# A change to a kernel

A Trainium2 kernel in raw Bass. Each change is traced through the code before it is run; then its result is given, and at the end why.

## The inputs

From the reference program:

~~~python
kernel_name = 'mk_prb_d2_jaxref_r8_e65a12'
~~~

The reference program's inputs, by name, type and shape:

~~~text
L0_attn_hidden_states: float32 [4, 256, 256]
L0_attn_q_a_w: float32 [192, 256]
L0_attn_q_a_ln_w: float32 [192]
L0_attn_q_a_ln_b: float32 [192]
L0_attn_q_b_w: float32 [2048, 192]
L0_attn_q_rope_w: float32 [1024, 192]
L0_attn_kv_a_w: float32 [128, 256]
L0_attn_kv_a_ln_w: float32 [64]
L0_attn_kv_a_ln_b: float32 [64]
L0_attn_kv_b_w: float32 [4096, 64]
L0_attn_o_w: float32 [256, 2048]
L0_ffn_w_norm: float32 [256]
L0_ffn_w_router: float32 [256, 32]
L0_ffn_w_gate: float32 [32, 256, 176]
L0_ffn_w_up: float32 [32, 256, 176]
L0_ffn_w_down: float32 [32, 176, 256]
L0_ffn_sw_gate: float32 [256, 704]
L0_ffn_sw_up: float32 [256, 704]
L0_ffn_sw_down: float32 [704, 256]
L0_ffn_w_shared_gate: float32 [256, 1]
L1_attn_Wq: float32 [256, 256]
L1_attn_Wk: float32 [256, 256]
L1_attn_Wv: float32 [256, 256]
L1_attn_Wo: float32 [256, 256]
L1_attn_o_norm_w: float32 [16]
L1_ffn_Wg: float32 [8, 256]
L1_ffn_W1: float32 [896, 256]
L1_ffn_W2: float32 [256, 896]
L1_ffn_W3: float32 [896, 256]
L1_ffn_A1: float32 [8, 32, 256]
L1_ffn_B1: float32 [8, 896, 32]
L1_ffn_A2: float32 [8, 32, 896]
L1_ffn_B2: float32 [8, 256, 32]
L1_ffn_A3: float32 [8, 32, 256]
L1_ffn_B3: float32 [8, 896, 32]
~~~

## The kernel

This version passes the check below. Parts that the changes do not touch are left out, as marked.

~~~python
from contextlib import ExitStack
import numpy as np
import concourse.bass as bass
from concourse import mybir
F32 = mybir.dt.float32
BF16 = mybir.dt.bfloat16
U32 = mybir.dt.uint32
ALU = mybir.AluOpType
ACT = mybir.ActivationFunctionType
AX = mybir.AxisListType
P = 128
B, S, D = 4, 256, 256
TOK = B * S
NT = TOK // P
QT = S // P
KD = D // P
# ... lines 17 to 20 left out
E0, TOPK0, F0, FS, CAP = 32, 4, 176, 704, 128
FH = F0 // 2
NF = -(-FS // P)
SETS = 2
# ... lines 25 to 30 left out
assert EPP * LOOPED == E0 - 2
# ... lines 32 to 48 left out
CF, CF_N = columns([("ident", P), ("q_even", S), ("q_odd", S), ("q_sin", S), ("k_cos", QT * DR), ("k_sin", QT * DR),
                    ("iota", E0), ("cos1", QT * D1), ("sin1", QT * D1), ("keep", QT * H1 * NB),
# ... lines 51 to 57 left out
def tables():
# ... lines 59 to 80 left out
    put("iota", np.tile(np.arange(E0), (P, 1)))
# ... lines 82 to 105 left out
def lay_out(a):
# ... lines 107 to 113 left out
    out = {"x": f["L0_attn_hidden_states"].reshape(TOK, D)}
# ... lines 115 to 128 left out
    out["w_route"] = tiles(np.concatenate([f["L0_ffn_w_router"], f["L0_ffn_w_shared_gate"],
                                           np.zeros((D, P - E0 - 1), np.float32)], 1))
# ... lines 131 to 134 left out
    out["w_gate_up"] = gu.reshape(E0, KD, P, 2 * F0).transpose(0, 2, 1, 3)
    out["w_down"] = f["L0_ffn_w_down"].reshape(E0, 2, FH, D).transpose(0, 2, 1, 3)
# ... lines 137 to 146 left out
class Strip:
    def __init__(self, whole, at, n):
        self.whole, self.at, self.end = whole, at, at + n
    def take(self, *shape):
        n = int(np.prod(shape))
        assert self.at + n <= self.end, "the strip is full"
        ap = self.whole[:, self.at:self.at + n]
        self.at += n
        if len(shape) == 2:
            return ap.rearrange("p (a b) -> p a b", b=shape[1])
        if len(shape) == 3:
            return ap.rearrange("p (a b c) -> p a b c", b=shape[1], c=shape[2])
        return ap
    def take_b(self, *shape):
        n = int(np.prod(shape))
        ap = self.take(n // 2).bitcast(BF16)
        if len(shape) == 2:
            return ap.rearrange("p (a b) -> p a b", b=shape[1])
        if len(shape) == 3:
            return ap.rearrange("p (a b c) -> p a b c", b=shape[1], c=shape[2])
        return ap
def along(ap, *dims):
    for at, n in dims:
        ap = ap.unsqueeze(at)
        shape = list(ap.shape)
        shape[at] = n
        ap = ap.broadcast_to(shape)
    return ap
def at_least(eng, sem, n):
    if not isinstance(n, int) or n > 0:
        eng.wait_ge(sem, n)
def program(nc, t, y):
    ctx = ExitStack()
    with ctx:
        def sem(name):
            return ctx.enter_context(nc.semaphore(name))
        sb = ctx.enter_context(nc.sbuf_tensor("sb", [P, SB_COLS], F32))
        cb = ctx.enter_context(nc.sbuf_tensor("cb", [P, CB_N], BF16))
        bank = [ctx.enter_context(nc.psum_tensor(f"bank{i}", [P, 512], F32)) for i in range(8)]
        whole = Strip(sb, 0, SB_COLS)
        cf = whole.take(CF_N)
        rows = whole.take(BC_N)
        acc = whole.take(NT, D)
        small = whole.take(SMALL)
        region1 = whole.take(4 * NT * D)
        region2 = whole.take(17920)
        region3 = whole.take(8448)
        region4 = whole.take(9728)
        def strip(region):
            return Strip(region, 0, region.shape[1])
# ... lines 197 to 209 left out
        sm = Strip(small, 0, SMALL)
        stats = sm.take(NT, 6)
        mv = sm.take(NT, 2)
        var, sd, rstd = sm.take(NT), sm.take(NT), sm.take(NT)
        ms, sd2, rrms = sm.take(NT), sm.take(NT), sm.take(NT)
        lat_stats, lat_mv = sm.take(2 * NT, 6), sm.take(2 * NT, 2)
        lat_var, lat_sd, lat_rstd = sm.take(2 * NT), sm.take(2 * NT), sm.take(2 * NT)
        gate_z, gate_e, gate1, gate = sm.take(NT), sm.take(NT), sm.take(NT), sm.take(NT)
        weight4 = sm.take(NT * TOPK0)
        dest = sm.take(NT * TOPK0).bitcast(U32)
        source = sm.take(NT * TOPK0).bitcast(U32)
        row_min = sm.take(4, QT)
        row_sum = sm.take(4, QT)
        row_inv = sm.take(4, QT)
        r1 = strip(region1)
        xn, xnT = r1.take(NT, D), r1.take(KD, TOK)
        x2, x2T = r1.take(NT, D), r1.take(KD, TOK)
        picked = strip(region1).take(NT * TOPK0, D)
        r2 = strip(region2)
        lat = r2.take(NT, LATW)
        w_lat = r2.take(KD, LATW)
        w_route = r2.take(KD, P)
        sw_up = r2.take(KD, 2 * NF * P)
        sw_down = r2.take(NF, D)
        hT = r2.take(NF, TOK)
        sgate, sup = r2.take(2, CH), r2.take(2, CH)
        zeros = small[:, SMALL - D:SMALL]
        r2 = strip(region2)
        qb = [r2.take(2, TOK) for _ in range(2)]
        q_tmp = r2.take(CH)
        probs = r2.take(4, QT, S)
        probsT = r2.take(2, QT, S)
        ctxT = r2.take(PAIRS, TOK)
        w_vo = r2.take(PAIRS, D)
        r3 = strip(region3)
        xe = r3.take(SETS, D)
        w_gu = [r3.take(KD, 2 * F0) for _ in range(SETS)]
        w_dn = [r3.take(2, D) for _ in range(SETS)]
        xeT = [r3.take(KD, P) for _ in range(2)]
        e_act, e_gu, e_hid = r3.take(2, 2, P), r3.take(2, 2, P), r3.take(2, 2, P)
        ye = r3.take(SETS, D)
        r4 = strip(region4)
        w_pair = [r4.take(2 * QL + 2 * 3 * KVL + 2 * D) for _ in range(2)]
        w_q = [w[:, 0:2 * QL].rearrange("p (h n) -> p h n", h=2) for w in w_pair]
        w_vk = [w[:, 2 * QL:2 * QL + 6 * KVL].rearrange("p (h n) -> p h n", h=2) for w in w_pair]
        w_o = [w[:, 2 * QL + 6 * KVL:].rearrange("p (h n) -> p h n", h=2) for w in w_pair]
        w_eff = [r4.take(2, 6 * DR) for _ in range(2)]
        qk = r4.take(4, TOK)
        kv_tok = r4.take(NT, 3 * KVL)
        r4 = strip(region4)
        logit, expo, prob = r4.take(NT, E0), r4.take(NT, E0), r4.take(NT, E0)
        route_max, route_sum, route_inv = r4.take(NT), r4.take(NT), r4.take(NT)
        top, top_at = r4.take(NT, 8), r4.take(NT, 8).bitcast(U32)
        chosen = r4.take(NT, TOPK0)
        onehot = r4.take(NT, TOPK0, E0)
        mask = r4.take(NT, E0)
        maskb = r4.take_b(NT, E0)
        place4, over, clipped = r4.take(NT * TOPK0), r4.take(NT * TOPK0), r4.take(NT * TOPK0)
        dest_f, source_f = r4.take(NT * TOPK0), r4.take(NT * TOPK0)
        assert r4.at <= 2 * 1280 + 2 * 768
        logit1, expo1, prob1 = sm.take(NT, E1), sm.take(NT, E1), sm.take(NT, E1)
        max1, sum1, inv1 = sm.take(NT), sm.take(NT), sm.take(NT)
        top1, top1_at, chosen1 = sm.take(NT, 8), sm.take(NT, 8).bitcast(U32), sm.take(NT, 2)
        share = sm.take(NT, 2)
        bias_g = sm.take(2, QT, HG * NB)
        o_var, o_sd, o_inv = sm.take(NT, H1), sm.take(NT, H1), sm.take(NT, H1)
        assert sm.at <= SMALL - D
        r1 = strip(region1)
        x1T = r1.take(KD, TOK)
        qkT = r1.take(4, TOK)
        v_tok = r1.take(NT, D)
# ... lines 281 to 287 stand in the diff
        phase = r2.at
        r2.take(NT * D)
        qk_tok = r2.take(NT, 2 * D)
        rope_tmp = r2.take(2, 2, 2 * D)
        kmean = r2.take(KD, B, H1 * NB)
        kblock = r2.take(KD, B * NB)
        r2 = Strip(region2, phase, NT * D)
        expert_of = [r2.take_b(NT, ER) for _ in range(2)]
        first_maskT = Strip(region2, phase + 7936, TOK).take_b(2, TOK)
        r2 = Strip(region2, phase, region2.shape[1] - phase)
        q_head = [r2.take(HG, S) for _ in range(2)]
        masked = r2.take(4, 3 * P)
        probs1 = r2.take(4, 3 * P)
        probs1T = r2.take(2, 3 * P)
        r2 = Strip(region2, phase, region2.shape[1] - phase)
        h_first = r2.take(NF1, CH)
        h_both = r2.take(NF1, CH)
        f_act, f_hid = r2.take(2, CH), r2.take(2, CH)
        squares = h_both.rearrange("p f n -> p (f n)")[:, 0:NT * D].rearrange("p (t h d) -> p (t h) d", h=H1, d=D1)
        r3 = strip(region3)
        w_qkvg = r3.take(KD, 3 * D + E1)
        w_o1, a13, w13 = r3.take(KD, D), r3.take(KD, 2 * ER), r3.take(KD, 2 * F1)
        rank = r3.take(NT, H1 * NB)
        share_rep = r3.take(4, P)
        r3 = strip(region3)
        am2, am2_tmp = r3.take(2, CH), r3.take(CH)
        r4 = strip(region4)
        b13 = r4.take(2, 2 * F1)
        second_maskT, step_maskT = r4.take_b(2, TOK), r4.take_b(2, TOK)
        shareT = r4.take(2, TOK)
        o_tok = r4.take(NT, D)
        r4 = strip(region4)
        score_blk = r4.take(NT * H1, NB)
        beats_first = [r4.take_b(QT * H1, NB - d) for d in range(1, NB)]
        beats_rest = [r4.take_b((NT - QT) * H1, NB - d) for d in range(1, NB)]
        assert r4.at <= 2 * 2 * F1
        buf = nc.dram_tensor("expert_in", [E0 * CAP, D], F32).ap()
        res = nc.dram_tensor("expert_out", [E0 * CAP, D], F32).ap()
        x_in = [sem(f"x_in{i}") for i in range(4)]
        cf_in, cb_in, rows_in, lat_in, route_in = (sem(n) for n in ("cf_in", "cb_in", "rows_in", "lat_in", "route_in"))
        up_in, down_in, zero_set, zero_in = (sem(n) for n in ("up_in", "down_in", "zero_set", "zero_in"))
        ln_stats, ln_mv, ln_var, ln_sd, ln_rstd = (sem(n) for n in ("ln_stats", "ln_mv", "ln_var", "ln_sd", "ln_rstd"))
        xn_done, ms_step, ms_var, ms_sd, ms_inv, x2_done = (
            sem(n) for n in ("xn_done", "ms_step", "ms_var", "ms_sd", "ms_inv", "x2_done"))
        acc_done = sem("acc_done")
        turned, turned_out = sem("turned"), sem("turned_out")
        lat_mm, lat_out, logit_mm = sem("lat_mm"), sem("lat_out"), sem("logit_mm")
        lat_st, lat_ag, lat_vr, lat_sdev, lat_rs, lat_norm, lat_scaled, lat_rope, lat_done = (
            sem(n) for n in ("lat_st", "lat_ag", "lat_vr", "lat_sdev", "lat_rs", "lat_norm", "lat_scaled", "lat_rope",
                             "lat_done"))
        pad_set, latT_mm, latT_out = sem("pad_set"), sem("latT_mm"), sem("latT_out")
        rt_max, rt_sub, rt_exp, rt_step, rt_mask, rt_pos, rt_dest = (
# ... lines 340 to 346 stand in the diff
        eb_in = [sem(f"eb_in{s}") for s in range(SETS)]
        y_stored = [sem(f"y_stored{s}") for s in range(SETS)]
        ex_t, ex_tout, ex_g, ex_act, ex_gu, ex_h, ex_done, ex_y = (
            sem(n) for n in ("ex_t", "ex_tout", "ex_g", "ex_act", "ex_gu", "ex_h", "ex_done", "ex_y"))
        pair_in = [sem(f"pair_in{i}") for i in range(2)]
        at_m, at_eff, at_q, at_qrope, at_qe = (sem(n) for n in ("at_m", "at_eff", "at_q", "at_qrope", "at_qe"))
        at_s, at_min, at_exp, at_inv, at_norm, at_t, at_tout, at_pv, at_ctx = (
            sem(n) for n in ("at_s", "at_min", "at_exp", "at_inv", "at_norm", "at_t", "at_tout", "at_pv", "at_ctx"))
        op_mm, op_add = sem("op_mm"), sem("op_add")
        l1_sd = sem("l1_sd")
        w3_in, b13_in, w2_in = sem("w3_in"), sem("b13_in"), sem("w2_in")
        qkv_mm, rope_mul, rope_add, v_out, qkT_mm, qkT_out = (
            sem(n) for n in ("qkv_mm", "rope_mul", "rope_add", "v_out", "qkT_mm", "qkT_out"))
        kmean_set, kmean_done, blk_mm, blk_step = (sem(n) for n in ("kmean_set", "kmean_done", "blk_mm", "blk_step"))
        blk_beats, blk_count, rest_beats, rest_count = (
            sem(n) for n in ("blk_beats", "blk_count", "rest_beats", "rest_count"))
        r1_step, r1_sub, r1_exp, r1_own, r1_share = (sem(n) for n in ("r1_step", "r1_sub", "r1_exp", "r1_own", "r1_share"))
        fill_mm, fill_out, step_mask, low_rank = (sem(n) for n in ("fill_mm", "fill_out", "step_mask", "low_rank"))
        bl_q, bl_bias, bl_s, bl_min, bl_exp, bl_inv, bl_t, bl_tout, bl_v, bl_o = (
            sem(n) for n in ("bl_q", "bl_bias", "bl_s", "bl_min", "bl_exp", "bl_inv", "bl_t", "bl_tout", "bl_v", "bl_o"))
        on_sq, on_step, on_sd, on_done = (sem(n) for n in ("on_sq", "on_step", "on_sd", "on_done"))
        f_mm, f_silu, f_h, f_x, f_x2, f_a2, f_am2, f_down = (
            sem(n) for n in ("f_mm", "f_silu", "f_h", "f_x", "f_x2", "f_a2", "f_am2", "f_down"))
        y_done, stored = sem("y_done"), sem("stored")
        def fills():
            out = [("low", j, h, c) for j in range(2) for h in range(2) for c in range(TOK // CH)]
            out += [("mask", k, h, c) for k in range(2) for h in range(2) for c in range(TOK // CH)]
            return out + [("share", k, 0, c) for k in range(2) for c in range(TOK // CH)]
        def turn_bank(g):
            return g % 4 if g < 8 else (2 if g < 12 else 6) + g % 2
        def uses():
            out = [(0, 0)]
            for f in range(1, NF1):
                out += [(f, 0), (f - 1, 1)]
            return out + [(NF1 - 1, 1)]
        first_heads, rest_heads = slice(0, QT * H1), slice(QT * H1, NT * H1)
        def compare(eng, heads, beats, step):
            for d in range(1, NB):
                eng.tensor_tensor(beats[d - 1], score_blk[:, heads, 0:NB - d], score_blk[:, heads, d:NB], ALU.is_ge)\
                    .then_inc(step, 1)
        def count(eng, heads, beats, step, n):
            ranks = rank.rearrange("p t (h n) -> p (t h) n", n=NB)[:, heads, :]
            for d in range(1, NB):
                eng.tensor_tensor(ranks[:, :, d:NB], ranks[:, :, d:NB], beats[d - 1], ALU.add).then_inc(step, 1)
                eng.wait_ge(step, n + 2 * d - 1)
                eng.tensor_tensor(ranks[:, :, 0:NB - d], ranks[:, :, 0:NB - d], beats[d - 1], ALU.subtract)\
                    .then_inc(step, 1)
                eng.wait_ge(step, n + 2 * d)
        block = ctx.enter_context(nc.Block())
        @block.sync
        def _(sp):
            x_t = t["x"].rearrange("(t p) d -> p t d", p=P)
            for i in range(4):
                sp.dma_start(acc[:, 2 * i:2 * i + 2, :], x_t[:, 2 * i:2 * i + 2, :]).then_inc(x_in[i], 16)
            sp.dma_start(cf, t["consts"]).then_inc(cf_in, 16)
            sp.dma_start(rows, t["rows"]).then_inc(rows_in, 16)
            sp.dma_start(w_lat, t["w_lat"]).then_inc(lat_in, 16)
            sp.dma_start(w_route, t["w_route"]).then_inc(route_in, 16)
            sp.dma_start(cb[:, :], t["consts_b"]).then_inc(cb_in, 16)
            sp.dma_start(sw_up, t["sw_up"]).then_inc(up_in, 16)
            sp.dma_start(sw_down, t["sw_down"]).then_inc(down_in, 16)
            def expert_gate_up(e, s):
                sp.dma_start(w_gu[s], t["w_gate_up"][bass.ds(e, 1)].rearrange("o p k n -> p (o k) n"))\
                    .then_inc(ew_in[s], 16)
            def expert_down(e, s):
                sp.dma_start(w_dn[s][0:FH], t["w_down"][bass.ds(e, 1)].rearrange("o p k n -> p (o k) n"))\
                    .then_inc(ed_in[s], 16)
            def expert_rows(e, s):
                sp.dma_start(xe[:, s, :], buf[bass.ds(e * CAP, CAP), :]).then_inc(eb_in[s], 16)
            for s in range(SETS):
                expert_gate_up(s, s)
                expert_down(s, s)
            sp.wait_ge(zero_set, 1)
            sp.dma_start(buf.rearrange("(r p) d -> p r d", p=P), along(zeros, (1, E0))).then_inc(zero_in, 16)
            def pair_weights(p, i):
                half = [w_eff[i][:, k, :].rearrange("p (g c) -> p g c", g=2)[:, :, DR:3 * DR] for k in range(2)]
                rope = t["w_rope"][bass.ds(p, 1)].rearrange("o l g c -> l (o g) c")
                sp.dma_start(w_pair[i], t["w_pair"][bass.ds(p, 1)].rearrange("o p n -> p (o n)")).then_inc(pair_in[i], 16)
                sp.dma_start(half[0], rope[0:P]).then_inc(pair_in[i], 16)
                sp.dma_start(half[1][0:QL - P], rope[P:QL]).then_inc(pair_in[i], 16)
            sp.wait_ge(rt_dest, 2)
            sp.wait_ge(eff_pad, 2)
            for i in range(2):
                pair_weights(i, i)
            sp.wait_ge(scattered, 16 * NT * TOPK0)
            for s in range(SETS):
                expert_rows(s, s)
            def next_experts(base, odd):
                for j in range(EPP):
                    e, s = base + j, (odd + j) % SETS
                    sp.wait_ge(ex_g, e + 1)
                    expert_rows(e + SETS, s)
                    expert_gate_up(e + SETS, s)
                    sp.wait_ge(ex_done, e + 1)
                    expert_down(e + SETS, s)
            for p in range(2, 4):
                sp.wait_ge(at_q, 6 * (p - 2) + 6)
                pair_weights(p, p % 2)
            next_experts(0, 0)
            with sp.Fori(0, LOOPED // 2 - 1) as i:
                for k in range(2):
                    sp.wait_ge(at_q, 12 * i + 6 * k + 18)
                    pair_weights(2 * i + k + 4, k)
                    next_experts(2 * EPP * i + EPP * (k + 1), (k + 1) % 2)
            next_experts(EPP * (LOOPED - 1), 1)
            sp.wait_ge(ex_y, E0)
            for s in range(SETS):
                sp.wait_ge(y_stored[s], 16 * E0 // SETS)
            for dst, name in ((w_qkvg, "w_qkvg"), (w_o1, "w_o1"), (a13, "a13"), (w13, "w13")):
                sp.dma_start(dst, t[name]).then_inc(w3_in, 16)
            sp.wait_ge(blk_count, 2 * (NB - 1))
            sp.wait_ge(rest_count, 2 * (NB - 1))
            sp.dma_start(b13, t["b13"]).then_inc(b13_in, 16)
            sp.wait_ge(bl_q, GROUPS * HG)
            sp.wait_ge(bl_s, GROUPS * HG)
            for dst, name in ((w2, "w2"), (a2, "a2"), (b2, "b2")):
                sp.dma_start(dst, t[name]).then_inc(w2_in, 16)
            for i in range(NT):
                sp.wait_ge(y_done, i + 1)
                sp.dma_start(y[i * P:(i + 1) * P, :], acc[:, i, :]).then_inc(stored, 16)
            sp.wait_ge(stored, 16 * NT)
        @block.gpsimd
        def _(pool):
            pool.memset(zeros, 0.0).then_inc(zero_set, 1)
            for i in range(NT):
                pool.wait_ge(xn_done, i + 1)
                pool.tensor_tensor(acc[:, i, :], acc[:, i, :], xn[:, i, :], ALU.add).then_inc(acc_done, 1)
            for u in range(2 * NF):
                pool.wait_ge(sh_act, 2 * u + 2)
                pool.tensor_tensor(hT[:, u // 2, (u % 2) * CH:(u % 2 + 1) * CH], sgate[:, u % 2, :], sup[:, u % 2, :],
                                   ALU.mult).then_inc(sh_h, 1)
            pool.wait_ge(rt_dest, 2)
            pool.wait_ge(zero_in, 16)
            for j in range(NT * TOPK0):
                pool.indirect_dma_start(buf[:, :], bass.IndirectOffsetOnAxis(ap=dest[:, j:j + 1], axis=0),
                                        x2[:, j // TOPK0, :], None, bounds_check=E0 * CAP - 1, oob_is_err=False)\
                    .then_inc(scattered, 16)
            pool.sem_inc(ye_free, SETS)
            with pool.Fori(0, E0 // SETS) as i:
                for s in range(SETS):
                    pool.wait_ge(ex_y, SETS * i + s + 1)
# ... lines 488 to 509 stand in the diff
                pool.wait_ge(rope_mul, 3 * i + 3)
                pool.tensor_tensor(qk_tok[:, i, :], rope_tmp[:, i % 2, 0, :], rope_tmp[:, i % 2, 1, :], ALU.add)\
                    .then_inc(rope_add, 1)
            pool.wait_ge(rest_beats, NB - 1)
            count(pool, rest_heads, beats_rest, rest_count, 0)
            pool.wait_ge(fill_out, 16)
            pool.tensor_tensor(step_maskT, second_maskT, first_maskT, ALU.subtract).then_inc(step_mask, 1)
            for j in range(2):
                pool.tensor_tensor(am_first[j], am_step[j], first_maskT, ALU.mult).then_inc(low_rank, 1)
            pool.wait_ge(step_mask, 1)
            for j in range(2):
                pool.wait_ge(low_rank, j + 1)
                pool.tensor_tensor(am_step[j], am_step[j], step_maskT, ALU.mult).then_inc(low_rank, 1)
        @block.scalar
        def _(act):
            act.wait_ge(ln_var, 1)
            act.activation(sd, var, ACT.Sqrt).then_inc(ln_sd, 1)
            act.wait_ge(ms_var, 1)
            act.activation(sd2, ms, ACT.Sqrt).then_inc(ms_sd, 1)
            def turned_copy(g, dst):
                act.wait_ge(turned, g + 1)
                act.activation(dst[:, :, (g % 4) * 2 * P:(g % 4 + 1) * 2 * P],
                               bank[turn_bank(g)][:, :].rearrange("p (k n) -> p k n", k=KD), ACT.Copy)\
                    .then_inc(turned_out, 1)
            for g in range(4):
                turned_copy(g, xnT)
            for i in range(NT):
                act.wait_ge(lat_mm, i + 1)
                act.activation(lat[:, i, :], bank[4 + i % 2][:, 0:LATW], ACT.Copy).then_inc(lat_out, 1)
            for g in range(4, 8):
                turned_copy(g, x2T)
            act.wait_ge(lat_vr, 1)
            act.activation(lat_sd, lat_var, ACT.Sqrt).then_inc(lat_sdev, 1)
            act.wait_ge(rt_sub, 4)
            act.activation(expo, logit, ACT.Exp).then_inc(rt_exp, 1)
            act.activation(gate_e, gate_z, ACT.Exp, scale=-1.0).then_inc(rt_exp, 1)
            for u in range(2 * NF):
                act.wait_ge(sh_mm, u + 1)
                if u >= 2:
                    act.wait_ge(sh_h, u - 1)
                act.activation(sgate[:, u % 2, :], bank[2 * (u % 2)][:, :], ACT.Silu).then_inc(sh_act, 1)
                act.activation(sup[:, u % 2, :], bank[2 * (u % 2) + 1][:, :], ACT.Copy).then_inc(sh_act, 1)
            def expert_tanh(e, s):
                act.wait_ge(ex_g, e + 1)
                act.activation(e_act[0:FH, s], bank[1][0:FH, 0:2 * P].rearrange("p (f n) -> p f n", f=2), ACT.Tanh,
                               scale=0.5).then_inc(ex_act, 1)
            def experts_in(u, base, odd, count=EPP):
                for place in range(3):
                    j = GATES.get((u, place), count)
                    if j < count:
                        expert_tanh(base + j + 1, (odd + j + 1) % 2)
            def unit(p, u):
                g = UNITS * p + u
                copy_probsT(act, g - 3, (u - 3) % 4)
                act.wait_ge(at_min, g + 1)
                at_least(act, at_t, g - 3)
                for q in range(QT):
                    act.activation(probs[:, u % 4, q, :], bank[3 + u % 2][:, q * S:(q + 1) * S], ACT.Exp, scale=-1.0,
                                   bias=row_min[:, u % 4, q:q + 1], accum_out=row_sum[:, u % 4, q:q + 1])\
                        .then_inc(at_exp, 1)
            def copy_probsT(act, g, slot):
                if isinstance(g, int) and g < 0:
                    return
                act.wait_ge(at_t, g + 1)
                at_least(act, at_pv, g - 1)
                act.activation(probsT[:, slot % 2], bank[5 + slot % 2][:, :].rearrange("p (a b) -> p a b", a=QT), ACT.Copy)\
                    .then_inc(at_tout, 1)
            for u in range(UNITS):
                unit(0, u)
            expert_tanh(0, 0)
# ... lines 580 to 584 left out
            for u in range(UNITS):
                unit(PAIRS - 1, u)
                experts_in(u, E0 - 2, 0, 1)
# ... lines 588 to 644 left out
            for c in range(TOK // CH):
# ... lines 646 to 654 left out
        def _(dve):
            for i in range(NT):
                dve.wait_ge(x_in[i // 2], 16)
                dve.bn_stats(stats[:, i, :], acc[:, i, :]).then_inc(ln_stats, 1)
# ... lines 659 to 662 left out
            dve.tensor_scalar(var, mv[:, :, 1], 1e-5, None, ALU.add).then_inc(ln_var, 1)
# ... lines 664 to 667 left out
            for i in range(NT):
                dve.tensor_scalar(xn[:, i, :], acc[:, i, :], mv[:, i, 0:1], rstd[:, i:i + 1], ALU.subtract, ALU.mult)\
# ... lines 670 to 673 left out
                if i == 1:
                    dve.wait_ge(ms_step, 2)
                    dve.tensor_scalar(ms, ms, 1e-6, None, ALU.add).then_inc(ms_var, 1)
# ... lines 677 to 692 left out
            dve.tensor_scalar(lat_var, lat_mv[:, :, 1], 1e-5, None, ALU.add).then_inc(lat_vr, 1)
            scores = [bank[6 + i][:, :].rearrange("p (t n) -> p t n", t=4) for i in range(2)]
            for i in range(2):
                dve.wait_ge(logit_mm, 4 * i + 4)
                dve.tensor_reduce(route_max[:, 4 * i:4 * i + 4], scores[i][:, :, 0:E0], AX.X, ALU.max).then_inc(rt_max, 1)
            for i in range(2):
                dve.wait_ge(rt_max, i + 1)
                dve.tensor_tensor(logit[:, 4 * i:4 * i + 4, :], scores[i][:, :, 0:E0],
                                  along(route_max[:, 4 * i:4 * i + 4], (2, E0)), ALU.subtract).then_inc(rt_sub, 1)
                dve.tensor_copy(gate_z[:, 4 * i:4 * i + 4], scores[i][:, :, E0]).then_inc(rt_sub, 1)
# ... lines 703 to 709 left out
            for q in range(QT):
                for name, a in (("k_cos", QL + KVL), ("k_sin", QL + KVL + DR)):
                    part = lat[:, q::QT, a:a + DR]
                    dve.tensor_tensor(part, part, along(table(name, QT, DR)[:, q, :], (1, B)), ALU.mult)\
                        .then_inc(lat_rope, 1)
            dve.wait_ge(lat_norm, 2 * NT)
            dve.tensor_tensor(lat[:, :, 0:QL + KVL], lat[:, :, 0:QL + KVL], along(row("lat_w"), (1, NT)), ALU.mult)\
                .then_inc(lat_scaled, 1)
            dve.wait_ge(lat_rope, 4)
            dve.tensor_tensor(kv_tok[:, :, KVL:2 * KVL], lat[:, :, QL + KVL:QL + KVL + DR], lat[:, :, QL + KVL + DR:LATW],
                              ALU.add).then_inc(lat_done, 1)
            dve.wait_ge(lat_scaled, 1)
            kv_b = along(row("lat_b")[:, QL:QL + KVL], (1, NT))
            for a in (0, 2 * KVL):
                dve.tensor_tensor(kv_tok[:, :, a:a + KVL], lat[:, :, QL:QL + KVL], kv_b, ALU.add).then_inc(lat_done, 1)
            dve.tensor_tensor(lat[:, :, 0:QL], lat[:, :, 0:QL], along(row("lat_b")[:, 0:QL], (1, NT)), ALU.add)\
                .then_inc(lat_done, 1)
            dve.wait_ge(rt_exp, 2)
            dve.tensor_reduce(route_sum, expo, AX.X, ALU.add).then_inc(rt_step, 1)
            dve.tensor_scalar(gate1, gate_e, 1.0, None, ALU.add).then_inc(rt_step, 1)
# ... lines 730 to 733 left out
            dve.tensor_tensor(prob, expo, along(route_inv, (2, E0)), ALU.mult).then_inc(rt_step, 1)
# ... lines 735 to 741 left out
            dve.tensor_copy(chosen, top_at[:, :, 0:TOPK0]).then_inc(rt_step, 1)
# ... lines 743 to 745 left out
            dve.tensor_tensor(flat, along(table("iota"), (1, NT * TOPK0)), along(chosen_flat, (2, E0)), ALU.is_equal)\
                .then_inc(rt_step, 1)
            dve.wait_ge(rt_step, 7 + 2 * NT)
            dve.tensor_reduce(mask, onehot.rearrange("p t k e -> p t e k"), AX.X, ALU.add).then_inc(rt_step, 1)
# ... lines 750 to 758 left out
            pos = bank[6][:, 0:NT * E0].rearrange("p (t e) -> p t e", e=E0)
            dve.tensor_tensor(onehot, onehot, along(pos, (2, TOPK0)), ALU.mult).then_inc(rt_step, 1)
            n = 9 + 2 * NT
            dve.wait_ge(rt_step, n)
            dve.tensor_reduce(place4, flat, AX.X, ALU.add).then_inc(rt_step, 1)
            dve.wait_ge(rt_step, n + 1)
            dve.tensor_scalar(over, place4, CAP - 0.5, None, ALU.is_gt).then_inc(rt_step, 1)
            dve.tensor_scalar(clipped, place4, CAP - 1.0, None, ALU.min).then_inc(rt_step, 1)
            dve.wait_ge(rt_step, n + 3)
            dve.scalar_tensor_tensor(source_f, chosen_flat, float(CAP), clipped, ALU.mult, ALU.add).then_inc(rt_step, 1)
            dve.scalar_tensor_tensor(weight4.rearrange("p (t k) -> p t k", k=TOPK0),
                                     over.rearrange("p (t k) -> p t k", k=TOPK0), 0.5, top[:, :, 0:TOPK0],
                                     ALU.is_lt, ALU.mult).then_inc(rt_step, 1)
            dve.wait_ge(rt_step, n + 5)
            dve.scalar_tensor_tensor(dest_f, over, 65536.0, source_f, ALU.mult, ALU.add).then_inc(rt_step, 1)
# ... lines 774 to 779 left out
            for i in range(NT):
                dve.wait_ge(sh_down, i + 1)
                dve.wait_ge(acc_done, i + 1)
                dve.scalar_tensor_tensor(acc[:, i, :], bank[i % 4][:, 0:D], gate[:, i:i + 1], acc[:, i, :],
                                         ALU.mult, ALU.add).then_inc(sh_add, 1)
# ... lines 785 to 792 left out
            def hidden(e, s):
                dve.wait_ge(ex_act, e + 1)
                gate_up = bank[1][0:FH, :].rearrange("p (j f n) -> p j f n", j=2, f=2)
                dve.scalar_tensor_tensor(e_gu[0:FH, s], e_act[0:FH, s], 1.0, gate_up[:, 0], ALU.add, ALU.mult)\
# ... lines 797 to 820 left out
                ins.then_inc(at_eff, 1)
            def queries(p, m, i, where):
                c, j = m // 3, m % 3
                half = slice(c * CH, (c + 1) * CH)
                dve.wait_ge(at_q, 6 * p + m + 1)
                at_least(dve, at_s, UNITS * (p - 1))
                at_least(dve, at_qe, 4 * p + 2 * c)
                name, dst = (("q_sin", q_tmp), ("q_even", qb[i][:, 0, half]), ("q_odd", qb[i][:, 1, half]))[j]
                dve.tensor_tensor(dst.rearrange("p (b s) -> p b s", s=S),
                                  where[:, :].rearrange("p (b s) -> p b s", s=S),
                                  along(table(name), (1, CH // S)), ALU.mult).then_inc(at_qrope, 1)
                if j == 2:
                    dve.wait_ge(at_qrope, 6 * p + m + 1)
                    dve.tensor_tensor(qb[i][DR:P, 0, half], qb[i][DR:P, 0, half], q_tmp[DR:P], ALU.add)\
                        .then_inc(at_qe, 1)
                    dve.tensor_tensor(qb[i][0:DR, 1, half], qb[i][0:DR, 1, half], q_tmp[0:DR], ALU.add)\
                        .then_inc(at_qe, 1)
            def minimum(g, u):
                dve.wait_ge(at_s, g + 1)
                at_least(dve, at_exp, 2 * g - 6)
                dve.tensor_reduce(row_min[:, u % 4, :], bank[3 + u % 2][:, :].rearrange("p (q n) -> p q n", q=QT),
                                  AX.X, ALU.min).then_inc(at_min, 1)
            def normalise(g, u):
                dve.wait_ge(at_exp, 2 * g + 2)
                dve.reciprocal(row_inv[:, u % 4, :], row_sum[:, u % 4, :]).then_inc(at_inv, 1)
                dve.wait_ge(at_inv, g + 1)
                for q in range(QT):
                    ins = dve.tensor_scalar(probs[:, u % 4, q, :], probs[:, u % 4, q, :], row_inv[:, u % 4, q:q + 1], None,
                                            ALU.mult)
                ins.then_inc(at_norm, 1)
            def context(g, p, u):
                dve.wait_ge(at_pv, g + 1)
                b, h = u // 2, u % 2
                dve.tensor_copy(ctxT[h * KVL:(h + 1) * KVL, bass.ds(p, 1), b * S:(b + 1) * S],
                                bank[2 + 5 * h][0:KVL, 0:S].unsqueeze(1)).then_inc(at_ctx, 1)
            def pair(p, i, first, last, experts):
                for u in range(UNITS):
                    g = UNITS * p + u
                    minimum(g, u)
                    experts(u, 0)
                    if not (first and u < 4):
                        context(g - 4, p - 1 if u < 4 else p, (u - 4) % UNITS)
                    if not (first and u < 1):
                        normalise(g - 1, u - 1)
                    experts(u, 1)
                    if not last:
                        if u == 0:
                            effective_qk(p + 1, 1 - i)
                        elif u == 1:
                            effective_vo(p + 1, bank[0])
                        else:
                            queries(p + 1, u - 2, 1 - i, bank[0])
                    experts(u, 2)
            def first_expert(u, place):
                if (u, place) == FIRST_ROWS:
                    dve.wait_ge(ex_t, 1)
                    rows_out(0)
                if (u, place) == FIRST_HIDDEN:
                    hidden(0, 0)
            effective_qk(0, 0)
            effective_vo(0, bank[1])
            for m in range(6):
                queries(0, m, 0, bank[m % 2])
            pair(0, 0, True, False, first_expert)
            with dve.Fori(0, LOOPED // 2) as i:
                for k in range(2):
                    pair(2 * i + 1 + k, 1 - k, False, False,
                         lambda u, place: experts_in(u, place, 2 * EPP * i + EPP * k, k))
            pair(PAIRS - 1, 1, False, True, lambda u, place: experts_in(u, place, E0 - 2, 0, 1))
            G = PAIRS * UNITS
# ... lines 891 to 897 stand in the diff
                dve.wait_ge(ln_rstd, i + 2)
# ... lines 899 to 905 stand in the diff
                dve.wait_ge(ln_stats, NT + i + 1)
                dve.bn_aggr(mv[:, i, :], stats[:, i, :]).then_inc(ln_mv, 1)
                if i:
                    normal1(i - 1)
            normal1(NT - 1)
            for i in range(NT):
                dve.wait_ge(qkv_mm, i + 1)
                at_least(dve, rope_add, i - 1)
                src = bank[4 + 2 * (i % 2)][:, :].rearrange("p (h d) -> p h d", d=D1)
                cos_t = table("cos1", QT, D1)[:, i % QT, :]
                sin_t = table("sin1", QT, D1)[:, i % QT, :]
                by_cos = rope_tmp[:, i % 2, 0, :].rearrange("p (h d) -> p h d", d=D1)
                by_sin = rope_tmp[:, i % 2, 1, :].rearrange("p (h d) -> p h d", d=D1)
                half = D1 // 2
                dve.tensor_tensor(by_cos, src, along(cos_t, (1, 2 * H1)), ALU.mult).then_inc(rope_mul, 1)
                dve.tensor_tensor(by_sin[:, :, 0:half], src[:, :, half:D1], along(sin_t[:, 0:half], (1, 2 * H1)), ALU.mult)\
                    .then_inc(rope_mul, 1)
                dve.tensor_tensor(by_sin[:, :, half:D1], src[:, :, 0:half], along(sin_t[:, half:D1], (1, 2 * H1)), ALU.mult)\
                    .then_inc(rope_mul, 1)
            dve.wait_ge(v_out, NT)
            dve.tensor_reduce(max1, logit1, AX.X, ALU.max).then_inc(r1_step, 1)
            dve.wait_ge(r1_step, 1)
            dve.tensor_tensor(logit1, logit1, along(max1, (2, E1)), ALU.subtract).then_inc(r1_sub, 1)
            dve.wait_ge(qkT_out, NT)
            dve.tensor_reduce(kblock, qkT[:, 2:4, :].rearrange("p k (n c) -> p k n c", c=CHUNK), AX.X, ALU.add)\
                .then_inc(kmean_done, 1)
            dve.wait_ge(kmean_done, 1)
            dve.wait_ge(kmean_set, 1)
            for k in range(KD):
                for h in range(HG):
                    at = (k * HG + h) * NB
                    dve.tensor_scalar(kmean[:, k, :, at:at + NB], kblock[:, k, :].rearrange("p (b n) -> p b n", n=NB),
                                      table("head_mean")[:, h:h + 1], None, ALU.mult).then_inc(kmean_done, 1)
            dve.wait_ge(r1_exp, 1)
            dve.tensor_reduce(sum1, expo1, AX.X, ALU.add).then_inc(r1_step, 1)
            dve.wait_ge(r1_step, 2)
            dve.reciprocal(inv1, sum1).then_inc(r1_step, 1)
            dve.wait_ge(r1_step, 3)
            dve.tensor_tensor(prob1, expo1, along(inv1, (2, E1)), ALU.mult).then_inc(r1_step, 1)
            dve.wait_ge(r1_step, 4)
            for i in range(NT):
                dve.max(top1[:, i, :], prob1[:, i, :]).then_inc(r1_step, 1)
            for i in range(NT):
                dve.wait_ge(r1_step, 5 + i)
                dve.max_index(top1_at[:, i, :], top1[:, i, :], prob1[:, i, :]).then_inc(r1_step, 1)
            dve.wait_ge(r1_step, 4 + 2 * NT)
            dve.tensor_copy(chosen1, top1_at[:, :, 0:2]).then_inc(r1_step, 1)
            dve.tensor_tensor(sum1, top1[:, :, 0], top1[:, :, 1], ALU.add).then_inc(r1_step, 1)
            dve.wait_ge(r1_step, 6 + 2 * NT)
            dve.reciprocal(inv1, sum1).then_inc(r1_step, 1)
            g_b = score_blk.rearrange("p (b n) m -> p b (n m)", b=B)
            for i in range(2):
                dve.wait_ge(blk_mm, 4 * i + 4)
                dve.tensor_tensor(g_b[:, 2 * i:2 * i + 2, :], bank[i][:, :].rearrange("p (b n) -> p b n", b=2),
                                  along(table("keep"), (1, 2)), ALU.mult).then_inc(blk_step, 1)
            dve.tensor_copy(rank.rearrange("p t (h n) -> p (t h) n", n=NB), along(table("later"), (1, NT * H1))).then_inc(blk_step, 1)
            dve.wait_ge(blk_step, 2)
            dve.tensor_tensor(g_b, g_b, along(table("force"), (1, B)), ALU.add).then_inc(blk_step, 1)
            dve.wait_ge(blk_step, 4)
            compare(dve, rest_heads, beats_rest, rest_beats)
            compare(dve, first_heads, beats_first, blk_beats)
            for k in range(2):
                for i in range(NT):
                    dve.tensor_scalar(expert_of[k][:, i, :], table("slot_expert"), chosen1[:, i, k:k + 1], None,
                                      ALU.is_equal).then_inc(r1_own, 1)
            dve.wait_ge(r1_step, 7 + 2 * NT)
            dve.tensor_tensor(share, top1[:, :, 0:2], along(inv1, (2, 2)), ALU.mult).then_inc(r1_step, 1)
            dve.wait_ge(r1_step, 8 + 2 * NT)
            for n in range(2 * NT):
                k, i = n // NT, n % NT
# ... lines 976 to 996 left out
            def masked_minimum(g, G, k, u, meanwhile):
# ... lines 998 to 1001 left out
                for q, (a, b) in enumerate(((0, P), (P, 3 * P))):
                    n = (b - a) // CHUNK
                    dve.tensor_tensor_reduce(
                        masked[:, u % 4, a:b].rearrange("p (n c) -> p n c", c=CHUNK),
                        bank[3 + u % 2][:, a:b].rearrange("p (n c) -> p n c", c=CHUNK),
                        along(bias_g[:, k, q, u * NB:u * NB + n], (2, CHUNK)), 1.0, HUGE, ALU.add, ALU.min,
# ... lines 1008 to 1012 left out
            def head_out(g, b, k, u):
# ... lines 1014 to 1016 left out
                dve.tensor_tensor(o_tok[:, bass.ds(QT * b, QT), h:h + D1],
                                  bank[2 + 5 * (u % 2)][:, 0:2 * P].rearrange("p (q n) -> p q n", q=QT)[:, :, u * D1:(u + 1) * D1],
                                  along(row_inv[:, u % 4, :], (2, D1)), ALU.mult).then_inc(bl_o, 1)
# ... lines 1020 to 1047 left out
            dve.tensor_reduce(o_var_f, squares, AX.X, ALU.add).then_inc(on_step, 1)
            dve.wait_ge(on_step, 1)
            dve.tensor_scalar(o_var, o_var, 1.0 / D1, 1e-6, ALU.mult, ALU.add).then_inc(on_step, 1)
# ... lines 1051 to 1053 left out
            dve.tensor_tensor(o_heads, o_heads, along(o_inv_f, (2, D1)), ALU.mult).then_inc(on_step, 1)
            dve.wait_ge(on_step, 4)
            dve.tensor_tensor(o_heads, o_heads, along(row("o_norm"), (1, NT * H1)), ALU.mult).then_inc(on_done, 2)
            m = 0
            for c in range(TOK // CH):
                cols = slice(c * CH, (c + 1) * CH)
                for f, k in uses():
# ... lines 1061 to 1069 left out
                    else:
# ... lines 1071 to 1074 left out
                        dve.tensor_tensor(h_both[:, f, :], h_both[:, f, :], h_first[:, f, :], ALU.add).then_inc(f_x2, 1)
# ... lines 1076 to 1084 left out
                for i in range(4):
                    dve.wait_ge(f_down, 4 * c + i + 1)
                    dve.tensor_tensor(acc[:, 4 * c + i, :], bank[i][:, 0:D], acc[:, 4 * c + i, :], ALU.add)\
                        .then_inc(y_done, 1)
        @block.tensor
        def _(pe):
# ... lines 1091 to 1135 left out
            for u in range(2 * NF):
# ... lines 1137 to 1141 left out
                if u == 7:
                    pe.wait_ge(rt_mask, 1)
                    pe.wait_ge(cb_in, 16)
                    pe.matmul(bank[6][:, 0:NT * E0], tableb("before"), maskb.rearrange("p t e -> p (t e)"),
                              start=True, stop=False, skip_group_check=True)
                    for i in range(NT - 1):
                        mm = pe.matmul(bank[6][:, (i + 1) * E0:NT * E0].rearrange("p (t e) -> p t e", e=E0),
                                       tableb("ones"), along(maskb[:, i, :], (1, NT - 1 - i)),
# ... lines 1150 to 1154 left out
            for i in range(NT):
                at_least(pe, sh_add, i - 3)
# ... lines 1157 to 1261 left out
            pe.wait_ge(sh_add, NT)
# ... lines 1263 to 1274 left out
            pair(PAIRS - 1, 1, 0, False, True, lambda u, place: experts_in(u, place, E0 - 2, E0 // 2 - 1, 0, 1))
# ... lines 1276 to 1289 left out
            for i in range(NT):
# ... lines 1291 to 1296 left out
                if i in (3, 5, 7):
                    g = 8 + (i - 3) // 2
                    turn1(g, xn1, xn_done, NT + 2 * (g % 4) + 2)
            pe.wait_ge(op_add, NT)
            pe.wait_ge(w3_in, 64)
            for i in range(NT):
                if i == 4:
                    turn1(11, xn1, xn_done, 2 * NT)
# ... lines 1305 to 1415 left out
            for c in range(TOK // CH):
# ... lines 1417 to 1451 left out
def kernel(**inputs):
# ... lines 1453 to 1458 left out
    y = nc.dram_tensor("out", (TOK, D), F32, kind="ExternalOutput").ap()
# ... lines 1460 to 1462 left out
~~~

## The check

Each version is built for the chip and then run in the instruction-level simulator with its race detector on. The run must end, and the outputs must be finite and agree with the reference within bounds. A version can fail by a data race, a semaphore race, a deadlock, NaN or inf, wrong values, a read of memory that it has not written, or a refusal by the build. The simulator fills memory that was never written with NaN and refuses most reads of bytes that still belong to an earlier tile.

## Change 1, to the kernel above

~~~diff
--- before.py
+++ after.py
@@ -281,7 +281,7 @@
         r1 = Strip(region1, KD * TOK, 4 * TOK + NT * D)
         w2, a2, b2 = r1.take(NF1, D), r1.take(NF1, ER), r1.take(2, D)
         oT = r1.take(KD, TOK)
-        xn1 = Strip(region1, KD * TOK, NT * D).take(NT, D)
+        xn1 = strip(region2).take(NT, D)
         r2 = strip(region2)
         am_first = [r2.take(2, TOK) for _ in range(2)]
         am_step = [r2.take(2, TOK) for _ in range(2)]
@@ -340,7 +340,8 @@
             sem(n) for n in ("rt_max", "rt_sub", "rt_exp", "rt_step", "rt_mask", "rt_pos", "rt_dest"))
         sh_mm, sh_act, sh_h, sh_down, sh_add = (sem(n) for n in ("sh_mm", "sh_act", "sh_h", "sh_down", "sh_add"))
         eff_pad = sem("eff_pad")
-        scattered, gathered, weighted, combined = (sem(n) for n in ("scattered", "gathered", "weighted", "combined"))
+        scattered, combined = sem("scattered"), sem("combined")
+        gathered = [sem(f"gathered{i}") for i in range(NT)]
         ew_in = [sem(f"ew_in{s}") for s in range(SETS)]
         ed_in = [sem(f"ed_in{s}") for s in range(SETS)]
         ye_free = sem("ye_free")
@@ -488,22 +489,14 @@
                     pool.dma_start(res[bass.ds((SETS * i + s) * CAP, CAP), :], ye[:, s, :]).then_inc(y_stored[s], 16)
                     pool.wait_ge(y_stored[s], 16 * i + 16)
                     pool.sem_inc(ye_free, 1)
-            for k in range(TOPK0):
-                for i in range(NT):
+            for s in range(SETS):
+                pool.wait_ge(y_stored[s], 16 * E0 // SETS)
+            for i in range(NT):
+                for k in range(TOPK0):
                     j = i * TOPK0 + k
-                    pool.indirect_dma_start(picked[:, k * NT + i, :], None, res[:, :],
+                    pool.indirect_dma_start(picked[:, j, :], None, res[:, :],
                                             bass.IndirectOffsetOnAxis(ap=source[:, j:j + 1], axis=0),
-                                            bounds_check=E0 * CAP - 1, oob_is_err=False).then_inc(gathered, 16)
-            pool.wait_ge(gathered, 16 * NT * TOPK0)
-            pool.wait_ge(sh_add, NT)
-            for k in range(TOPK0):
-                rows_k = picked[:, k * NT:(k + 1) * NT, :]
-                weight_k = along(weight4.rearrange("p (t k) -> p t k", k=TOPK0)[:, :, k], (2, D))
-                pool.tensor_tensor(rows_k, rows_k, weight_k, ALU.mult).then_inc(weighted, 1)
-            for k in range(TOPK0):
-                pool.wait_ge(weighted, k + 1)
-                at_least(pool, combined, k)
-                pool.tensor_tensor(acc, acc, picked[:, k * NT:(k + 1) * NT, :], ALU.add).then_inc(combined, 1)
+                                            bounds_check=E0 * CAP - 1, oob_is_err=False).then_inc(gathered[i], 16)
             pool.wait_ge(op_mm, NT)
             pool.memset(kmean, 0.0).then_inc(kmean_set, 1)
             for i in range(NT):
@@ -891,7 +884,7 @@
             normalise(G - 1, UNITS - 1)
             for g in range(G - 4, G):
                 context(g, PAIRS - 1, g % UNITS)
-            dve.wait_ge(combined, TOPK0)
+            dve.wait_ge(sh_add, NT)
             def normal1(i):
                 dve.wait_ge(l1_sd, i + 1)
                 dve.reciprocal(rstd[:, i:i + 1], sd[:, i:i + 1]).then_inc(ln_rstd, 1)
@@ -899,7 +892,15 @@
                 dve.tensor_scalar(xn1[:, i, :], acc[:, i, :], mv[:, i, 0:1], rstd[:, i:i + 1], ALU.subtract, ALU.mult)\
                     .then_inc(xn_done, 1)
             for i in range(NT):
+                dve.wait_ge(gathered[i], 16 * TOPK0)
+                for k in range(TOPK0):
+                    j = i * TOPK0 + k
+                    if k:
+                        dve.wait_ge(combined, j)
+                    dve.scalar_tensor_tensor(acc[:, i, :], picked[:, j, :], weight4[:, j:j + 1], acc[:, i, :],
+                                             ALU.mult, ALU.add).then_inc(combined, 1)
                 dve.wait_ge(op_mm, i + 1)
+                dve.wait_ge(combined, TOPK0 * (i + 1))
                 dve.tensor_tensor(acc[:, i, :], bank[i % 2][:, 0:D], acc[:, i, :], ALU.add).then_inc(op_add, 1)
                 dve.wait_ge(op_add, i + 1)
                 dve.bn_stats(stats[:, i, :], acc[:, i, :]).then_inc(ln_stats, 1)
~~~

### Trace

1. The diff in order.
 - `xn1` moves from region1 columns 2048..4095 to region2 columns 0..2047.
 - `gathered` becomes eight semaphores, `weighted` goes, and `scattered` and `combined` stay.
 - Pool waits for both `y_stored`, then gathers tile by tile into `picked[:, j, :]`. Its multiply and add loops go.
 - DVE waits `sh_add` at NT instead of `combined` at TOPK0.
 - DVE per tile: waits for `gathered[i]`, runs four chained `scalar_tensor_tensor` into `acc[:, i, :]`, then makes a new wait on `combined` before the `op_add` instruction.

2. Semaphore total. Counting the printed names gives 145 before. The four names of the edited line become 2 + 8 = 10, so the total is 151. The Trainium skill's overview gives 256 per NeuronCore; some of them are reserved, so the growth likely fits.

3. Are all rows of `res` stored before a gather reads them? The storing loop runs E0 // SETS = 16 trips. On each it waits `y_stored[s]` for 16*i + 16, which is 256 on the last. The new waits ask for 16*32//2 = 256 on both. Every store has landed when the first gather is issued.

4. Gather indices. i=0: j = 0..3, columns 0..1023. i=3: j = 12..15, columns 3072..4095. i=7: j = 28..31, ending at 8191. Region1 has 4*8*256 = 8192 columns, so the last slice ends exactly at the limit. `source[:, j:j+1]` uses j = i*4+k, as `weight4`'s "(t k)" view does, and DVE reads `picked[:, j, :]` with `weight4[:, j:j+1]`. Row, weight and token tile agree.

5. Does the gather overwrite a live `x2`? The scatters read `x2`. SP waits `scattered` for 16*32 = 512 before `expert_rows`, and Pool reaches the gathers only after `ex_y` = 32, which needs those rows. The scatter sources are finished. The shared up projection that reads `x2T` precedes `sh_h`, which Pool produces with `sh_act` waits before its scatters. The gathers' place on Pool after the expert stores is unchanged.

6. Counts of `gathered[i]`. Four DMAs each add 16, total 64; DVE waits 16 * TOPK0 = 64. The DMA page warns that a partial count of overlapping DMAs proves nothing. Here 64 is the full sum and no later DMA uses the same semaphore, so all four have landed.

7. The `combined` chain. i=0: k=0 runs unwaited and makes 1; k=1 waits 1; k=2 waits 2; k=3 waits 3; the total is 4, and the output add waits 4. i=3: k=0 unwaited, k=1 waits 13, k=2 waits 14, k=3 waits 15, the add waits 16. i=7: the last additions wait 29, 30, 31, and the add waits 32. The first k of each tile reads `acc[:, i, :]`, last written under `sh_add`; DVE waited `sh_add` = 8. Since the Vector page says queue order alone does not make a same-engine read-after-write safe, these waits matter, and each dependent pair has one. Then `op_add` i+1 is awaited before `bn_stats`, as before.

8. Operand legality. `picked[:, j, :]` and `acc[:, i, :]` are [128, 256] fp32 in SBUF, both starting at partition 0. The scalar is [128, 1] fp32. The operation is (picked * weight) + acc, the sum the removed Pool code made in another order. Rounding alone changes.

9. Is part of `picked` overwritten before its use? `x1T` covers region1 columns 0..2047, which are picks 0..7, tiles 0 and 1. The first layer-1 turn, g=8, waits `xn_done` = NT + 2, so tiles 0 and 1 are normalised. DVE consumed picks 0..7 under `combined` 4 and 8 before that. g=8 writes columns 0..255 and 1024..1279 (picks 0 and 4); g=11 writes 768..1023 and 1792..2047 (picks 3 and 7). None touches tile 2 or later, whose picks begin at column 2048.

10. `qkT` covers 2048..6143 and `v_tok` 6144..8191, picks 8..31. Their values come from qkv matmuls after `pe.wait_ge(op_add, NT)`, and `op_add` = 8 lies behind `combined` = 32. Ordered. The old `xn1` at 2048..4095 would have hit tiles 2 and 3, but it has moved.

11. New home of `xn1`: region2 0..2047, which is `qb[0]` with 2*1024 columns. Who reads `qb[0]` last? The final `pair(PAIRS - 1, 1, ...)` uses index 1 at 2048..4095, and its `last` flag suppresses further `queries`. The preceding pair used index 0. `minimum(G - 1, ...)` waits `at_s` = G, past every earlier score matmul, and matmuls complete in program order by the TensorE page. `normalise` and `context` follow, so DVE's first `xn1` write is ordered after the reads.

12. `ctxT` starts at 4096 + 512 + 2048 + 1024 = 7680, and `w_vo` follows. The output projection reads these while `xn1` is written at 0..2047; no overlap. `am_first[0]` also occupies 0..2047. Its printed writer is Pool after `rest_beats`, `rest_count` and `fill_out` = 16. DVE reaches the compares after `qkT_out` = NT, which needs all qkv matmuls and hence all transposes of `xn1`. `am_step[0]` begins at 4096. The fill copies are left out; the Pool expression makes `am_step` their natural target, not `am_first`.

13. Deadlock. DVE tile 0 needs `gathered[0]`, which needs only expert stores. Pool's next wait, `op_mm` = NT, comes after all gathers. PE reaches turn g=8 after its i=3 product; DVE needs `op_mm` = 3 for `normal1(1)` on trip i=2, already supplied. No cycle.

14. Did the removed Pool waits protect anything else? The kmean memset stays behind `op_mm` = NT, and `acc` is now touched by DVE alone in this phase. Any left-out wait on `combined` cannot be tested here; the printed lines show none.

15. No fault stands. The riskiest new access is `xn1` over `qb[0]`, closed by `dve.wait_ge(at_s, g + 1)` in the last `minimum`; next is `x1T` over picks 0..7, closed by `dve.wait_ge(combined, TOPK0 * (i + 1))` ahead of `xn_done`. The forecast is that the version passes.

Verdict before the run: it passes the check (chance of passing: 88 in 100).

### Result

The version passed the check.

## Why change 1 passed

A near version failed with a data race:

~~~text
RaceCondition: Single-core race (core 0)
WRITE(sb) without proper synchronization with prior op WRITE(sb) that updates gathered2 to 16, but this WRITE only waited on gathered2 >= 0. The prior op is SDMA packets on SWDGE queue 0 (qPoolDynamic) engines 0,1,2,3,4,5,6,7,8,9,10,11,12,13,14,15 (#72 on engine 0).
Prior Instruction I-642 :  PL DMACopy out=[dt.float32@sb_set+9609:[[51849, 128], [1, 256]]] in=[dt.float32@expert_out_set:[[256, 4096], [1, 256]], dt.uint32@sb_set+5649:[[51849, 128], [1, 1]], R[Pool_val_4095_640]] queue=qPoolDynamic mode=Copy oob_is_err=False cce_op=AluOpType.bypass single_packet=False ant_dge_precooked=False  update:S[gathered2]+=16
[cut]
~~~

From that version to this one:

~~~diff
--- before.py
+++ after.py
@@ -282,5 +282,5 @@
         w2, a2, b2 = r1.take(NF1, D), r1.take(NF1, ER), r1.take(2, D)
         oT = r1.take(KD, TOK)
-        xn1 = Strip(region1, KD * TOK, NT * D).take(NT, D)
+        xn1 = strip(region2).take(NT, D)
         r2 = strip(region2)
         am_first = [r2.take(2, TOK) for _ in range(2)]
~~~

The riskiest place is where normalised tiles land while later gathers are in flight. `normal1(0)` runs inside trip i=1, when DVE has waited `gathered[0]` and `gathered[1]` but not `gathered[2]`.

The near version kept `xn1 = Strip(region1, KD * TOK, NT * D).take(NT, D)`. Its tile 0 fills region1 columns 2048..2303, exactly `picked[:, 8, :]`, the first gather of tile 2. The message names a pool DMACopy from `expert_out` that updates gathered2 to 16, and a later WRITE that "only waited on gathered2 >= 0". The printed part of the message does not name that WRITE. The only line that differs moves `xn1`, and of the `xn1` tiles only tile 0 is written before its columns' gathers have been waited for, so it is the `tensor_scalar` into `xn1[:, 0, :]`.

The passing line `xn1 = strip(region2).take(NT, D)` puts the output at region2 columns 0..2047, outside `picked`. Those columns were `qb[0]`. The last pair uses index 1, and its `dve.wait_ge(at_s, g + 1)` reaches every score before DVE writes there.

Before the change, region1 was safe: `dve.wait_ge(combined, TOPK0)` came after all gathers and all adds. The new per-tile waits give that up. The deciding rule is the message's: a write over a DMA's destination must be ordered after that DMA's completion, here by a wait on its semaphore. The DMA skill page agrees that only the full increment shows the data has landed.

On a chip. No chip run of this version is shown, and a pass in the simulator leaves that open.

The trace in hindsight. Step 10 decided it: the old `xn1` at 2048..4095 "would have hit tiles 2 and 3, but it has moved". The near run confirms this for tile 2. For tile 3 the columns overlap but there would be no race: picks 12..15 lie under `xn1` tiles 4..7, which are written from trip i=5 on, after `gathered[3]` has been waited for and those picks have been added. Only `xn1` tile 0, over pick 8, is written too early. Step 11 supplies the other half, the new home over `qb[0]`. Step 15 ranks that reuse first, while the near run shows the `picked` overlap was the fault avoided.

Step 10 overstates the hit on tile 3, as said above. Step 8 is loose: for each element of `acc` both versions add k = 0..3 and then the projection, so only the order across tiles changes, and a change in rounding is not shown. Recounted: 145 - 4 + 10 = 151 semaphores, 64 per `gathered[i]`, `combined` ending at 32, `ctxT` at 7680.

Step 12 guessed the target of the left-out fill copies. Steps 9 to 11 rest partly on left-out PE and scalar lines. The pass settles those doubts for the simulator only.

To carry over. When one wait for all gathers is split into per-tile waits, compare every buffer written inside the tile loop with the destinations of the gathers not yet waited for, column by column, and then check the last readers of any buffer's new place.
